# A change to a kernel

A Trainium2 kernel in raw Bass. Each change is traced through the code before it is run; then its result is given, and at the end why.

## The inputs

From the reference program:

~~~python
kernel_name = 'mk_conv_seq_d4_conv_nhwc768_r4_a6371a'
~~~

The reference program's inputs, by name, type and shape:

~~~text
x: float32 [4, 16, 16, 192]
L0_conv_norm1_g: float32 [192]
L0_conv_norm1_b: float32 [192]
L0_conv_qkv_w: float32 [192, 576]
L0_conv_qkv_b: float32 [576]
L0_conv_proj_w: float32 [192, 192]
L0_conv_proj_b: float32 [192]
L0_conv_rel_pos_h: float32 [27, 16]
L0_conv_rel_pos_w: float32 [27, 16]
L0_conv_norm2_g: float32 [192]
L0_conv_norm2_b: float32 [192]
L0_conv_mlp_w1: float32 [192, 768]
L0_conv_mlp_b1: float32 [768]
L0_conv_mlp_w2: float32 [768, 192]
L0_conv_mlp_b2: float32 [192]
L1_conv_wq: float32 [192, 576]
L1_conv_bq: float32 [576]
L1_conv_wk: float32 [192, 576]
L1_conv_bk: float32 [576]
L1_conv_wv: float32 [192, 576]
L1_conv_bv: float32 [576]
L1_conv_rel_pos_0: float32 [31, 48]
L1_conv_rel_pos_1: float32 [31, 48]
L1_conv_wo: float32 [576, 192]
L1_conv_bo: float32 [192]
L1_conv_ln1_scale: float32 [192]
L1_conv_ln1_offset: float32 [192]
L1_conv_ln2_scale: float32 [192]
L1_conv_ln2_offset: float32 [192]
L1_conv_w1: float32 [192, 768]
L1_conv_b1: float32 [768]
L1_conv_w2: float32 [768, 192]
L1_conv_b2: float32 [192]
L2_conv_g1: float32 [192]
L2_conv_beta1: float32 [192]
L2_conv_w_qkv: float32 [192, 576]
L2_conv_b_qkv: float32 [576]
L2_conv_w_proj: float32 [192, 192]
L2_conv_b_proj: float32 [192]
L2_conv_rel_pos_h: float32 [27, 16]
L2_conv_rel_pos_w: float32 [27, 16]
L2_conv_g2: float32 [192]
L2_conv_beta2: float32 [192]
L2_conv_w_fc1: float32 [192, 768]
L2_conv_b_fc1: float32 [768]
L2_conv_w_fc2: float32 [768, 192]
L2_conv_b_fc2: float32 [192]
L3_conv_w1: float32 [2, 8, 24, 24]
L3_conv_b1: float32 [2, 8, 24]
L3_conv_w2: float32 [2, 8, 24, 24]
L3_conv_b2: float32 [2, 8, 24]
~~~

## The kernel

This version passes the check below. Parts that the changes do not touch are left out, as marked.

~~~python
from contextlib import ExitStack
import numpy as np
import concourse.bass as bass
from concourse import mybir
F32 = mybir.dt.float32
F32R = mybir.dt.float32r
ALU = mybir.AluOpType
ACT = mybir.ActivationFunctionType
AX = mybir.AxisListType
NB, IMG, C = 4, 16, 192
TOK = IMG * IMG
NT = NB * TOK
TILES = NT // 128
CK = C // 2
HEADS, HALF = 12, 6
# ... lines 16 to 18 left out
EDGE = 14
INNER = EDGE * EDGE
HALF_IN = INNER // 2
RIGHT = IMG * (IMG - EDGE)
BORDER = IMG * IMG - INNER
EDGES = 2 * BORDER
FIRST_EDGE = NB * INNER
PAD_KEYS = INNER - (IMG - EDGE) ** 2
FIRST_PAD = FIRST_EDGE + EDGES
PROBS = 2 * FIRST_EDGE + 2 * EDGES + 4 * EDGES
WINDOWS = 6
FREQ = IMG // 2 + 1
MODES = IMG * FREQ
MT = MODES // 2
NBLK, BS = 8, C // 8
SHRINK = 0.01
class Layer:
    def __init__(self, index, head_dim, window, eps, gelu):
        self.index, self.hd, self.win, self.eps, self.gelu = index, head_dim, window, eps, gelu
        self.pads = IMG % window != 0
        self.dim = HEADS * head_dim
        self.scale = head_dim ** -0.5
# ... lines 41 to 47 stand in the diff
        self.npad = PAD_KEYS if self.pads else 0
        self.keys = NT + self.npad
        self.pc = self.npad // 2
        self.vtiles = 2 * NB + 2 if self.pads else TILES
        self.tiles = 1 if head_dim == 16 else 2
        self.ring = 6 if head_dim == 16 else 4
# ... lines 54 to 62 stand in the diff
        self.pv_heads = 4 if self.pads else 2
        self.pv_steps = 5 if self.pads else 4
        self.max_units = 6 if self.pads else 4
# ... lines 66 to 69 left out
LAYERS = [Layer(0, 16, 14, 1e-5, ACT.Gelu), Layer(1, 48, 16, 1e-5, ACT.Gelu_apprx_tanh),
          Layer(2, 16, 14, 1e-6, ACT.Gelu)]
def border():
    right = [(y, x, 0 if y < EDGE else 2) for y in range(IMG) for x in range(EDGE, IMG)]
    return right + [(y, x, 1) for y in range(EDGE, IMG) for x in range(EDGE)]
def key_constants(L):
# ... lines 76 to 82 stand in the diff
        hot[w - 1 - kw, :, 1, j] = 1
    if not L.pads:
        for j in range(TOK):
# ... lines 86 to 91 left out
        for i, (y, x, window) in enumerate(border()):
# ... lines 93 to 97 left out
    for kh in range(w):
        for kw in range(w):
# ... lines 100 to 102 left out
            if kw < real:
                masks[WINDOWS, j] = 1
            elif kh < real:
                masks[WINDOWS + 1, j] = 1
# ... lines 107 to 113 stand in the diff
            m[:WINDOWS, j] = -BIG
            m[b % 2 * 3 + window, j] = 0
            m[WINDOWS, j] = -BIG if window == 0 else 0
# ... lines 117 to 121 left out
    at = FIRST_EDGE + k * (EDGES + PAD_KEYS)
    return slice(at, at + EDGES)
def inner_keys(b, part=None):
    if part is None:
        return slice(b * INNER, (b + 1) * INNER)
    return slice(b * INNER + part * HALF_IN, b * INNER + (part + 1) * HALF_IN)
# ... lines 128 to 130 left out
def fourier():
# ... lines 132 to 137 left out
    inv = np.stack([(cos * weight).T, (-sin * weight).T])
    fwd = fwd.reshape(2, 128, 2 * MODES).transpose(1, 0, 2)
    inv = inv.reshape(2, 2, MT, TOK).transpose(2, 1, 0, 3)
    return np.ascontiguousarray(fwd, np.float32), np.ascontiguousarray(inv, np.float32)
class Count:
    def __init__(self, nc, ctx, name, per_layer, step=1):
        self.sem = ctx.enter_context(nc.semaphore(name))
        self.base = [sum(per_layer[:i]) for i in range(len(per_layer) + 1)]
        self.step = step
    def at(self, layer, i):
        return self.sem, self.step * (self.base[layer] + i + 1)
SLOTS = max(L.ring for L in LAYERS)
MAX_BANK, TR_BANK, O_BANK = (0, 1), 5, (6, 7)
def alternate(main, extra):
    taken = 0
    for i, step in enumerate(main):
# ... lines 154 to 161 left out
def first_chunk(L, heads):
# ... lines 163 to 165 left out
    for k, unit in enumerate(u for u in chunk_units(0) if u not in early):
        out.append((*unit, k % 4))
        if L.pads and unit == ("q", 0, 1):
            out.append(("split", 0, 0, 0))
    out += [("aug", h, 0, 0) for h in range(heads)]
    return out + [("v", t, 0, 4 + 2 * (t % 2)) for t in range(L.vtiles)]
# ... lines 172 to 182 stand in the diff
        values = [("pv", first, k, 0) for k in range(L.pv_steps)] if h and h % L.pv_heads == 0 else []
        for k in range(L.units):
            main.append((("scores", h, k, 0), 2 * INNER if k < NB else 2 * EDGES if k == NB else 4 * EDGES))
# ... lines 186 to 202 left out
    end = sum(wide for step, wide in main[:main.index((("scores", HEADS - 2, 0, 0), 2 * INNER))])
    spent, taken, turned = 0, 0, 1
    for step, wide in main:
# ... lines 206 to 214 left out
        if taken == len(maxima) and turned < HEADS and step[0] == "scores":
            out.append(("maxT", turned, 0, 0))
            turned += 1
        if step == ("scores", HEADS - 2, 1, 0):
# ... lines 219 to 225 stand in the diff
    out += first_chunk(L, L.per_chunk)
    units = [unit for c in range(1, L.chunks) for unit in chunk_units(c)]
    beside = [(*unit, 2 + k % 2) for k, unit in enumerate(units[:4 * L.tiles])]
# ... lines 229 to 235 left out
    waiting = list(range(upfront * L.per_chunk, HEADS))
    ready, scored = upfront * L.per_chunk, 0
    def lay_out_heads():
        while waiting and waiting[0] < ready and waiting[0] - L.ring < scored:
            out.append(("aug", waiting.pop(0), 0, 0))
    finished = []
    for h in range(0, HEADS, 2):
# ... lines 243 to 250 left out
        first = L.tiles - 1 if h else 4
        fill = extra[:first] + spread(maxima[:6], extra[first:]) + maxima[6:]
        for k, part in enumerate(finished):
            fill.insert(min(1 + 3 * k, len(fill)), part)
        for step, filled in alternate(main, fill):
# ... lines 256 to 260 left out
            else:
                out.append(step)
                if step[0] == "rw" and step[2] == 1:
                    ready = (step[1] + 1) * L.per_chunk
# ... lines 265 to 273 stand in the diff
            out.append(("weights", 0, 0, 0))
    out += finished
    assert not units and not waiting
    return out
def attention_steps(L):
    n = L.index
    out = []
# ... lines 281 to 288 stand in the diff
    out += [(step, m, 0, (m + 2) % 4) for m in range(2, FM) for step in ("up", "gelu")]
    out += [("down", t, 0, 4 + t % 4) for t in range(4)]
# ... lines 291 to 298 left out
    for L in LAYERS:
        for step, i, u, bank in attention_steps(L):
# ... lines 301 to 307 left out
def _build(nc, ctx, io, out):
    def sb(where, name, shape, dt=F32):
        return where.enter_context(nc.sbuf_tensor(name, shape, dt))
    def count(name, per_layer, step=1):
        return Count(nc, ctx, name, per_layer, step)
    X = sb(ctx, "X", [128, TILES, C])
    XNOS = sb(ctx, "XNOS", [128, TILES * C])
    XN = XNOS[:, :].rearrange("p (t c) -> p t c", t=TILES)
    OS = XNOS[:, 0:NT].rearrange("p (k t) -> p k t", k=2)
    XT = sb(ctx, "XT", [CK, 2, NT])
    IDN = sb(ctx, "IDN", [128, 128])
    STAT = sb(ctx, "STAT", [128, TILES, 6])
    MV = sb(ctx, "MV", [128, TILES, 2])
# ... lines 321 to 324 left out
    COL = [sb(ctx, f"COL{L.index}", [128, 8 + 2 * L.chunks + FM]) for L in LAYERS]
    SKB = [sb(ctx, f"SKB{L.index}", [CK, L.chunks]) for L in LAYERS]
    VB = [sb(ctx, f"VB{L.index}", [128, L.dim]) for L in LAYERS]
    B2 = [sb(ctx, f"B2_{L.index}", [128, C]) for L in LAYERS]
    RB = [sb(ctx, f"RB{L.index}", [CK, 2, L.rel, L.per_chunk]) for L in LAYERS]
    PS = ctx.enter_context(nc.psum_tensor("PS", [128, 8, 512], F32))
    mem = []
    for L in LAYERS:
# ... lines 333 to 336 left out
        attn = ExitStack()
        rw = L.per_chunk * L.win
        m["OT"] = sb(attn, f"OT{n}", [128, L.groups, NT])
        m["REL"] = sb(attn, f"REL{n}", [rw, 2, 2, NT] if L.tiles == 1 else [2 * rw, 2, NT], F32R)
        m["QHL"] = sb(attn, f"QHL{n}", [CK, 3 if L.pads else 2, NT], F32R)
        m["KHL"] = sb(attn, f"KHL{n}", [CK, 3 if L.pads else 2, L.keys], F32R)
        m["QA"] = sb(attn, f"QA{n}", [max(L.depth), L.tiles, L.ring, NT], F32R)
        m["KA"] = sb(attn, f"KA{n}", [max(L.depth), L.tiles, L.ring, L.keys], F32R)
# ... lines 345 to 353 stand in the diff
            m["k"] = sb(attn, f"KD{n}", [CK, NT])[:, :]
            m["PT"] = sb(attn, f"PT{n}", [128, 2, 2, NT])
            m["KC"] = sb(attn, f"KC{n}", [L.rows - L.rel_row, TOK])[:, :]
# ... lines 357 to 360 left out
        m["SUMS"] = sb(attn, f"SUMS{n}", [128, 2, L.per_group * NT // 128])
# ... lines 362 to 382 left out
    def per(f):
        return [f(L) for L in LAYERS] + [0]
    dve_step = ctx.enter_context(nc.semaphore("dve_step"))
# ... lines 386 to 388 left out
    wqkv_in = count("wqkv_in", [1, 1, 1, 0], 16)
    wp_in = count("wp_in", [1, 1, 1, 0], 16)
# ... lines 391 to 400 stand in the diff
    skb_done = count("skb_done", [1, 1, 1, 0])
    mean_var = count("mean_var", [4, 4, 4, 0])
# ... lines 403 to 421 left out
    maxT_done = count("maxT_done", [HEADS] * 3 + [0])
    max_row_in = [count(f"max_row_in{p}", per(lambda L: HALF * L.max_dmas), 16)
                  for p in (0, 1)]
# ... lines 425 to 435 stand in the diff
    up_psum = count("up_psum", [2 * FM] * 3 + [0])
    gelu_done = count("gelu_done", [2 * FM] * 3 + [0])
    down_psum = count("down_psum", [TILES] * 3 + [0])
# ... lines 439 to 460 left out
    def by_window(ap, b=NB):
        first = b * INNER
        edges = ap[:, first:first + b * BORDER].rearrange("r (b e) -> r b e", b=b)
        return (ap[:, 0:first].rearrange("r (b y x) -> r b y x", b=b, y=EDGE),
                edges[:, :, 0:RIGHT].rearrange("r b (y x) -> r b y x", y=IMG),
                edges[:, :, RIGHT:].rearrange("r b (y x) -> r b y x", x=EDGE))
    def by_place(ap):
        return ap[:, :, 0:EDGE, 0:EDGE], ap[:, :, :, EDGE:], ap[:, :, EDGE:, 0:EDGE]
    def rel_views(L, m, step, u, bank, low):
        axis, rows = int(step == "rw"), L.per_chunk * L.win
        if L.tiles == 2:
            p = slice(axis * rows, (axis + 1) * rows)
            tile, part = image(m["REL"][p, low, :]), slice(8 * u, 8 * u + 8)
# ... lines 474 to 483 left out
        src = PS[0:rows, bank, :].rearrange("r (x b y) -> r b y x", b=NB, x=8)
        if u == 0:
            return [(inner[:, :, :, 0:8], src[:, :, 0:EDGE, :]), (bottom[:, :, :, 0:8], src[:, :, EDGE:, :])]
# ... lines 487 to 493 stand in the diff
    @block.sync
    def _(sp):
        for tiles in (slice(0, TILES // 2), slice(TILES // 2, TILES)):
            sp.dma_start(X[:, tiles, :], io["x"].rearrange("(t p) c -> p t c", p=128)[:, tiles, :])\
                .then_inc(x_in[tiles.start > 0].sem, 16)
        for dst, src in ((IDN[:, :], io["idn"]), (EPS[:, :], io["eps"]), (COL[0][:, :], io["col0"])):
            sp.dma_start(dst, src).then_inc(first_in.sem, 16)
        def load_wqkv(n):
            sp.dma_start(WQKV[:, :, 0:3 * LAYERS[n].dim], io[f"wqkv{n}"]).then_inc(wqkv_in.sem, 16)
        def load_constants(L):
            n, m = L.index, mem[L.index]
            rows = L.rows - L.rel_row
            sp.dma_start(m["KC"], io[f"kc{n}"]).then_inc(masks_in.sem, 16)
            if L.pads:
                sp.dma_start(m["QM"], io["qm"]).then_inc(masks_in.sem, 16)
            sp.wait_ge(*masks_in.at(n, 1 if L.pads else 0))
            for s in range(L.ring):
                if L.pads:
                    sp.dma_start(raw(m["KA"][L.rel_row:L.rows, 0, s, :]), m["KC"]).then_inc(aug_const.sem, 16)
                    sp.dma_start(raw(m["QA"][L.mask_row:L.max_row, 0, s, :]), m["QM"]).then_inc(aug_const.sem, 16)
                else:
                    for tile, row, size in ((1, L.rel_row, rows), (0, 2 * L.hd, 2 * L.win)):
                        kdst = raw(m["KA"][row:row + size, tile, s, :])
# ... lines 517 to 522 stand in the diff
        for L in LAYERS:
            n = L.index
            for dst, src in ((RB[n][:, :, :, :], io[f"rb{n}"]), (VB[n][:, :], io[f"vb{n}"].partition_broadcast(128)),
                             (B2[n][:, :], io[f"b2_{n}"].partition_broadcast(128)),
                             (COL[n][:, :], io[f"col{n}"]))[:3 if n == 0 else 4]:
                sp.dma_start(dst, src).then_inc(const_in.sem, 16)
        load_proj(0)
        load_constants(LAYERS[0])
        for L, step, h, u, bank in all_steps():
            n, m = L.index, mem[L.index]
            if step == "aug":
                s, c, i = h % L.ring, h // L.per_chunk, h % L.per_chunk
                if h >= L.ring:
                    sp.wait_ge(*scores_psum.at(n, L.units * (h - L.ring + 1) - 1))
                hd, end = L.hd, L.tiles - 1
                mine = slice(i, None, L.per_chunk)
                sp.wait_ge(*q_lo.at(n, c))
# ... lines 540 to 544 left out
                for dst, src in moves:
                    sp.dma_start(raw(dst), raw(src)).then_inc(aug_in[s].sem, 16)
                sp.wait_ge(*k_lo.at(n, c))
# ... lines 548 to 552 left out
                for dst, src in moves:
                    sp.dma_start(raw(dst), raw(src)).then_inc(aug_in[s].sem, 16)
                sp.wait_ge(*rh_done.at(n, 2 * c + 1))
                sp.wait_ge(*rw_done.at(n, 2 * c + 1))
# ... lines 557 to 562 left out
                for dst, src in moves:
                    sp.dma_start(raw(dst), raw(src)).then_inc(aug_in[s].sem, 16)
            elif step == "maxT":
                s, p = h % L.ring, h % 2
                row = m["QA"][L.max_row:L.rows, L.tiles - 1, s, :]
                sp.wait_ge(*maxT_done.at(n, h))
# ... lines 569 to 573 left out
                for dst, src in moves:
                    sp.dma_start(raw(dst), raw(src)).then_inc(max_row_in[p].sem, 16)
            elif step == "weights":
                for wait in chunk_read(L, L.chunks - 1):
                    sp.wait_ge(*wait)
                sp.dma_start(m["W1"][:, :, :], io[f"w1_{n}"]).then_inc(mlp_in.sem, 16)
                sp.dma_start(m["W2"][:, :, :], io[f"w2_{n}"]).then_inc(mlp_in.sem, 16)
            elif step == "sums":
# ... lines 582 to 588 stand in the diff
                    .then_inc(inv_stored.sem, 16)
            elif step == "divide":
                if h == 0 and L.pads:
                    sp.wait_ge(*k_lo.at(n, L.chunks - 1))
                sp.wait_ge(*inv_stored.at(n, h))
                sp.dma_start(m["OT"][:, h, :], inverses(L, h).unsqueeze(1).broadcast_to([L.per_group, L.slot, NT]))\
                    .then_inc(inv_in.sem, 16)
            elif step == "proj" and h == 0 and u == 0:
                if n + 1 < len(LAYERS):
                    sp.wait_ge(*rw_done.at(n, 2 * L.chunks - 1))
                    load_wqkv(n + 1)
            elif step == "ln" and h == 1 and u == 1:
                sp.wait_ge(*x_mid.at(n, TILES - 1))
                if n + 1 == len(LAYERS):
                    for dst, src in ((FW[:, :, :], io["fwd"]), (GI[:, :, :, :], io["inv"]),
                                     (WS[:, :, :, :, :], io["ws"]), (SB1[:, :, :], io["sb1"]),
                                     (SB2[:, :, :, :], io["sb2"].partition_broadcast(MT))):
                        sp.dma_start(dst, src).then_inc(spectral_in.sem, 16)
                else:
                    load_constants(LAYERS[n + 1])
            elif step == "down" and h == TILES - 1 and n + 1 < len(LAYERS):
                sp.wait_ge(*x_end.at(n, TILES - 1))
                load_proj(n + 1)
        for half in range(2):
            t = TILES // 2
            sp.wait_ge(*y_done.at(3, (half + 1) * t - 1))
            sp.dma_start(out[half * t * 128:(half + 1) * t * 128, :].rearrange("(t p) c -> p t c", p=128),
                         Y[:, half * t:(half + 1) * t, :]).then_inc(y_out.sem, 16)
        sp.wait_ge(*y_out.at(3, 1))
    @block.gpsimd
    def _(pool):
        def prepare(L):
            n, m = L.index, mem[L.index]
# ... lines 622 to 634 stand in the diff
                nc.gpsimd.memset(m["BV"][:, :, L.hd + 1:], 0.0)
                nc.gpsimd.memset(m["BV"][:, :, L.hd:L.hd + 1], 1.0)
                nc.gpsimd.tensor_copy(m["BV"][:, :, 0:L.hd],
# ... lines 638 to 640 left out
        for L, step, i, u, bank in all_steps():
            n, m = L.index, mem[L.index]
            if step in ("q", "k") and u == 1 and not (L.pads and step == "q"):
                part, done, hi_done, lo_done = (m["QHL"], q_done, q_hi, q_lo) if step == "q" else \
# ... lines 645 to 651 left out
                nc.gpsimd.tensor_copy(part[:, 0, :], m[step]).then_inc(hi_done.sem, 1)
# ... lines 653 to 657 left out
            elif step == "turn" and i == 0 and L.pads:
                pool.wait_ge(*xt_done.at(n, 2 * u + 1))
                for k in range(2):
                    for dst, src in zip(by_window(m["XP"][:, k, :]), by_place(image(XT[:, k, :]))):
                        ins = nc.gpsimd.tensor_copy(dst[:, 2 * u:2 * u + 2], src[:, 2 * u:2 * u + 2])
                ins.then_inc(xp_done.sem, 1)
# ... lines 664 to 668 left out
            elif step == "ln" and i == 1:
                pool.wait_ge(*xn_done.at(n, TILES + 4 * u + 3))
                for t in range(4 * u, 4 * u + 4):
                    ins = nc.gpsimd.tensor_tensor(X[:, t, :], X[:, t, :], B2[n][:, :], ALU.add)
# ... lines 673 to 687 left out
    def _(act):
        act.wait_ge(*first_in.at(0, 2))
        for L, step, i, u, bank in all_steps():
# ... lines 691 to 704 left out
            elif step in ("q", "k"):
# ... lines 706 to 709 left out
                dst = m[step][:, u * 512:(u + 1) * 512]
# ... lines 711 to 713 left out
                else:
                    if i == 0 and u == 0:
                        act.wait_ge(*skb_done.at(n, 0))
                    pieces = [(dst, PS[0:CK, bank, :])]
                    if L.pads and u == 1:
                        here = FIRST_PAD - 512
                        pieces = [(m["k"][:, 512:FIRST_PAD], PS[0:CK, bank, 0:here]),
                                  (m["k"][:, edge_keys(1)], PS[0:CK, bank, here:])]
                    for dst, src in pieces:
                        ins = nc.scalar.activation(dst, src, ACT.Identity, bias=SKB[n][:, i:i + 1], scale=L.scale)
                    ins.then_inc(k_done.sem, 1)
            elif step in ("rh", "rw"):
# ... lines 726 to 729 left out
                for dst, src in rel_views(L, m, step, u, bank, 0):
                    ins = nc.scalar.activation(dst, src, ACT.Copy)
                ins.then_inc((rh_hi_done if step == "rh" else rw_hi_done).sem, 1)
            elif step == "scores":
                h, k = i, u
# ... lines 735 to 740 stand in the diff
                                      (EDGES, 2 * FIRST_EDGE, 2 * EDGES) if k == 4 else
                                      (L.pc, 2 * FIRST_EDGE + 2 * EDGES, 4 * EDGES))
                    dst, src = m["PT"][0:size, h % 4, at:at + wide], PS[0:size, bank, 0:wide]
                else:
                    if h >= 2:
                        act.wait_ge(*pv_done.at(n, L.pv_steps * (h // 2 - 1) + 2 * (k // 2) + 1))
                    dst, src = m["PT"][:, h % 2, k % 2, (k // 2) * 512:(k // 2 + 1) * 512], PS[:, bank, :]
                act.wait_ge(*scores_psum.at(n, j))
                nc.scalar.activation(dst, src, ACT.Exp).then_inc(probs_done.sem, 1)
            elif step == "copy_o":
                act.wait_ge(*pv_done.at(n, (i + 1) * L.per_group // L.pv_heads * L.pv_steps - 1))
                if i:
                    act.wait_ge(*o_done.at(n, 2 * i - 1))
                elif L.pads:
                    act.wait_ge(*q_lo.at(n, L.chunks - 1))
                for k in range(2):
                    pieces = [(OS[:, k, :], PS[:, O_BANK[k], :])]
                    if L.pads:
                        pieces = zip(by_place(OS[:, k, :].rearrange("p (b y x) -> p b y x", b=2, y=IMG)),
                                     by_window(PS[:, O_BANK[k], :], 2))
                    for dst, src in pieces:
                        ins = nc.scalar.activation(dst, src, ACT.Copy)
                    ins.then_inc(o_copied.sem, 1)
            elif step == "gelu":
# ... lines 765 to 767 left out
                nc.scalar.activation(m["HT"][:, i, u * 512:(u + 1) * 512], PS[:, bank, :], L.gelu,
                                     bias=COL[n][:, b1:b1 + 1]).then_inc(gelu_done.sem, 1)
# ... lines 770 to 776 left out
        for u in range(8):
            cc, r, half = u // 4, u // 2 % 2, u % 2
            act.wait_ge(*s1_psum.at(3, u))
            nc.scalar.activation(O1[:, cc, r, half * 2 * MODES:(half + 1) * 2 * MODES], PS[0:CK, u, 0:2 * MODES],
                                 ACT.Relu, bias=SB1[:, cc, r:r + 1]).then_inc(s1_done.sem, 1)
    @block.vector
    def _(dve):
        steps = [0]
        def link(ins):
            steps[0] += 1
            ins.then_inc(dve_step, 1)
            dve.wait_ge(dve_step, steps[0])
        dve.wait_ge(*first_in.at(0, 2))
        for L, step, i, u, bank in all_steps():
            n, m = L.index, mem[L.index]
            if step == "ln":
                s, tiles = i, range(4 * u, 4 * u + 4)
                if n + s == 0:
                    dve.wait_ge(*x_in[u].at(0, 0))
                for t in tiles:
# ... lines 797 to 800 left out
                    ins = nc.vector.bn_stats(STAT[:, t, :], X[:, t, :])
                link(ins)
                for t in tiles:
                    ins = nc.vector.bn_aggr(MV[:, t, :], STAT[:, t, :])
                ins.then_inc(mean_var.sem, 1)
                dve.wait_ge(*mean_var.at(n, 2 * s + u))
# ... lines 807 to 813 stand in the diff
                for t in tiles:
                    nc.vector.tensor_scalar(XN[:, t, :], X[:, t, :], MV[:, t, 0:1], RSTD[:, t:t + 1],
                                            ALU.subtract, ALU.mult).then_inc(xn_done.sem, 1)
            elif step == "v":
# ... lines 818 to 820 left out
                    dve.wait_ge(*const_in.at(0, 10))
                dve.wait_ge(*v_psum.at(n, t))
# ... lines 823 to 832 stand in the diff
                    dve.wait_ge(*const_in.at(0, 10))
                nc.vector.tensor_scalar(SKB[n][:, :], COL[n][0:CK, 8 + L.chunks:8 + 2 * L.chunks], L.scale,
                                        None, ALU.mult).then_inc(skb_done.sem, 1)
            elif step == "split":
# ... lines 837 to 842 left out
                for k in range(3):
                    ins = nc.vector.tensor_copy(hi[k], src[k])
                ins.then_inc(q_hi.sem, 1)
                dve.wait_ge(*q_hi.at(n, i))
                nc.vector.tensor_copy(m["QHL"][:, 2, :], m["QHL"][:, 0, :].bitcast(F32))
                for k in range(3):
                    ins = nc.vector.tensor_tensor(lo[k], src[k], hi[k].bitcast(F32), ALU.subtract)
                ins.then_inc(q_lo.sem, 1)
            elif step == "k" and u == 0 and L.pads:
                if i:
                    dve.wait_ge(*k_lo.at(n, i - 1))
                nc.vector.tensor_scalar(m["k"][:, FIRST_PAD:FIRST_PAD + PAD_KEYS],
                                        COL[n][0:CK, 8 + L.chunks + i:9 + L.chunks + i].broadcast_to([CK, PAD_KEYS]),
                                        L.scale, None, ALU.mult).then_inc(pad_keys.sem, 1)
            elif step in ("rh", "rw"):
                hi_done, done = (rh_hi_done, rh_done) if step == "rh" else (rw_hi_done, rw_done)
                dve.wait_ge(*hi_done.at(n, 2 * i + u))
                for (lo, src), (hi, _) in zip(rel_views(L, m, step, u, bank, 1), rel_views(L, m, step, u, bank, 0)):
                    ins = nc.vector.tensor_tensor(lo, src, hi.bitcast(F32), ALU.subtract)
                ins.then_inc(done.sem, 1)
            elif step == "max":
# ... lines 864 to 866 left out
                if not L.pads:
                    dst, src = nm[:, 2 * u:2 * u + 2], PS[:, bank, :].rearrange("p (a k) -> p a k", a=2)
                elif u < NB:
                    dst = nm[0:HALF_IN, 2 * u:2 * u + 2]
                    src = PS[0:HALF_IN, bank, 0:2 * INNER].rearrange("p (a k) -> p a k", a=2)
                else:
                    dst, src = nm[0:EDGES, 4 + u:5 + u], PS[0:EDGES, bank, 0:EDGES + PAD_KEYS]
                nc.vector.tensor_reduce(dst, src, AX.X, ALU.max, negate=True).then_inc(max_done.sem, 1)
                if u == L.max_units - 1:
                    if h == 0:
                        dve.wait_ge(*hl_zero.at(n, 0))
# ... lines 878 to 884 left out
                    for full, hi, lo in parts:
                        ins = nc.vector.tensor_copy(hi, full)
                    ins.then_inc(max_hi.sem, 1)
                    dve.wait_ge(*max_hi.at(n, h))
                    for full, hi, lo in parts:
                        ins = nc.vector.tensor_tensor(lo, full, hi.bitcast(F32), ALU.subtract)
                    ins.then_inc(max_lo.sem, 1)
# ... lines 892 to 898 left out
            elif step == "inverse":
                dve.wait_ge(*sums_in.at(n, i))
# ... lines 901 to 906 stand in the diff
            elif step == "down":
                if i % 4 == 0:
                    dve.wait_ge(*x_biased.at(n, i // 4))
                dve.wait_ge(*down_psum.at(n, i))
                nc.vector.tensor_tensor(X[:, i, :], X[:, i, :], PS[:, bank, 0:C], ALU.add).then_inc(x_end.sem, 1)
# ... lines 912 to 934 left out
        for t in range(TILES):
            dve.wait_ge(*inv_psum.at(3, t))
            nc.vector.tensor_tensor(Y[:, t, :], X[:, t, :], PS[:, t, 0:C], ALU.add).then_inc(y_done.sem, 1)
    @block.tensor
    def _(pe):
        free_by = {}
        def claim(bank, event):
            if bank in free_by:
                pe.wait_ge(*free_by[bank])
            free_by[bank] = event
        def mm(dst, lhsT, rhs, start, stop, loose=False):
            return nc.tensor.matmul(dst, lhsT, rhs, start=start, stop=stop, skip_group_check=loose)
        pe.wait_ge(*first_in.at(0, 2))
        for L, step, i, u, bank in all_steps():
            n, m, D = L.index, mem[L.index], L.dim
            if step == "turn":
                s = i
                for k in range(2):
                    claim(bank + k, xt_done.at(n, 4 * s + 2 * u + k))
                    for t in range(4):
                        pe.wait_ge(*xn_done.at(n, TILES * s + 4 * u + t))
# ... lines 956 to 958 left out
            elif step == "v":
                t, rows = i, v_rows(L, i)
                pe.wait_ge(*(xp_done.at(n, 1) if L.pads else xt_done.at(n, 2 * (t // 4) + 1)))
                wide = min(D, 288)
                for g in range(D // wide):
                    claim(bank + g, v_done.at(n, t))
                    for k in range(2):
# ... lines 966 to 972 stand in the diff
                                  WQKV[:, k, 2 * D + g * wide:2 * D + (g + 1) * wide], k == 0, k == 1)
                last.then_inc(v_psum.sem, 1)
            elif step in ("q", "k"):
                c, part = i, int(step == "k")
# ... lines 977 to 979 left out
                tokens = m["XP"] if permuted else XT
# ... lines 981 to 985 left out
            elif step in ("rh", "rw"):
# ... lines 987 to 991 left out
                rows = L.per_chunk * L.win
# ... lines 993 to 1000 left out
            elif step == "max":
                h, s, j = i, i % L.ring, L.max_units * i + u
                bank = MAX_BANK[j % 2]
                if u == 0:
                    pe.wait_ge(*aug_at(L, h))
                    pe.wait_ge(*aug_const.at(n, const_rows[n] - 1))
                claim(bank, max_done.at(n, j))
                if not L.pads:
                    for a in range(2):
                        k = 2 * u + a
                        for tile in range(2):
                            deep = L.depth[0] if tile == 0 else L.max_row
                            last = mm(PS[:, bank, a * TOK:(a + 1) * TOK],
                                      m["QA"][0:deep, tile, s, k * 128:(k + 1) * 128],
                                      m["KA"][0:deep, tile, s, u * TOK:(u + 1) * TOK], tile == 0, tile == 1)
# ... lines 1016 to 1023 stand in the diff
                              m["KA"][0:L.max_row, 0, s, at:at + EDGES + PAD_KEYS], True, True)
                last.then_inc(max_psum.sem, 1)
# ... lines 1026 to 1043 left out
                                      m["KA"][0:deep, tile, s, k0:k0 + 128],
                                      m["QA"][0:deep, tile, s, b * TOK:(b + 1) * TOK],
# ... lines 1046 to 1060 left out
                                  m["QA"][0:L.rows, 0, s, FIRST_EDGE:NT], True, True)
                last.then_inc(scores_psum.sem, 1)
            elif step == "pv":
# ... lines 1064 to 1070 stand in the diff
                     for h in pair for k in range(2)}
                if not L.pads:
                    b = u
# ... lines 1074 to 1079 left out
                elif u < NB:
                    b = u
                    pe.wait_ge(*probs_done.at(n, L.units * pair[-1] + u))
                    for kc in range(2):
# ... lines 1084 to 1090 stand in the diff
                    if i == 0:
                        pe.wait_ge(*pad_values.at(n, 0))
                    for e in range(2):
# ... lines 1094 to 1102 left out
                last.then_inc(pv_done.sem, 1)
            elif step == "proj":
                t = i
                if t == 0 and u == 0:
                    pe.wait_ge(*wp_in.at(n, 0))
# ... lines 1108 to 1114 stand in the diff
                if u:
                    last.then_inc(proj_psum.sem, 1)
            elif step == "up":
# ... lines 1118 to 1134 left out
        pe.wait_ge(*x_end.at(2, TILES - 1))
        for bank in range(8):
# ... lines 1137 to 1170 left out
def _pack(inputs):
# ... lines 1172 to 1175 left out
    def rows(w, parts):
# ... lines 1177 to 1182 left out
    for L, (prefix, keys) in zip(LAYERS, names):
        n = L.index
        g1, o1, g2, o2, rh, rw, wp, bp, w1, b1, w2, b2 = (f(prefix + k) for k in keys.split())
# ... lines 1186 to 1194 left out
        at = 0
        for v, parts in ((g1, CK), (o1, CK), (g2, CK), (o2, CK), (bqkv[:2 * L.dim], CK), (b1, 128)):
            c = cols(v, parts)
# ... lines 1198 to 1205 stand in the diff
            rb[:, i, 1, :, i] = rw.T
        arrays |= {f"col{n}": col, f"wqkv{n}": rows(wqkv, CK), f"wp{n}": place.reshape(128, L.groups, C),
                   f"rb{n}": rb.reshape(CK, 2, L.rel, L.per_chunk), f"w1_{n}": rows(w1, CK),
# ... lines 1209 to 1214 left out
    per = CK // BS
# ... lines 1216 to 1235 left out
~~~

## The check

Each version is built for the chip and then run in the instruction-level simulator with its race detector on. The run must end, and the outputs must be finite and agree with the reference within bounds. A version can fail by a data race, a semaphore race, a deadlock, NaN or inf, wrong values, a read of memory that it has not written, or a refusal by the build. The simulator fills memory that was never written with NaN and refuses most reads of bytes that still belong to an earlier tile. The race detector takes semaphore waits and drains, with what follows from them, as order. Queue order serves between TensorE's matmuls and transposes, except in the row-tile case below; on another engine it does not order a compute instruction's write after an earlier compute instruction's read, whatever the distance. It also counts as data races, when nothing orders them, two engines on one PSUM bank and 32-partition quadrant, reads included; two matmuls from different row tiles of one tiling mode into one bank and quadrant; and two Pool instructions in which different Q7 cores both read or both write the same 16 partitions, the cores being counted from each operand's start partition. A wait on an engine's compute instruction covers its earlier compute instructions. Most reads of SBUF or PSUM bytes last written under another tensor's name are refused, padding included.

## Change 1, to the kernel above

~~~diff
--- before.py
+++ after.py
@@ -41,7 +41,10 @@
         self.per_chunk = CK // head_dim
         self.chunks = HEADS // self.per_chunk
         self.slot = 32 if head_dim == 16 else 64
-        self.vcol = 32 if head_dim == 16 else 49
+        self.vcol = 32 if head_dim == 16 else 50
+        self.spans = ((0, 0, 16),) if head_dim == 16 else ((1, 0, 31), (33, 31, 48))
+        self.ones = slice(16, 17) if head_dim == 16 else slice(0, 33, 32)
+        self.sum_row = self.ones.start
         self.per_group = 128 // self.slot
         self.groups = HEADS // self.per_group
         self.rel = 2 * window - 1
@@ -54,9 +57,9 @@
         parts = 2 if self.tiles == 1 else 1
         self.rel_row = 3 * head_dim if self.tiles == 1 else head_dim
         self.mask_row = self.rel_row + 2 * parts * window
-        self.max_row = self.mask_row + (WINDOWS + 2 if self.pads else 0)
-        self.rows = self.max_row + 2
-        self.depth = (self.rows,) if self.tiles == 1 else (2 * head_dim + 2 * window, self.rows)
+        self.max_row = 126
+        self.rows = 128
+        self.depth = (self.rows,) * self.tiles
         self.aug_dmas = 3 if self.tiles == 1 else 6
         self.score_banks, self.unit_banks = ((2, 3, 4), (5,)) if self.tiles == 1 else ((2, 3), (4, 5))
         self.units = 6 if self.pads else 4
@@ -76,7 +79,7 @@
     w, parts = L.win, 2 if L.tiles == 1 else 1
     n = L.keys if L.pads else TOK
     hot = np.zeros((w, parts, 2, n), np.float32)
-    masks = np.zeros((WINDOWS + 2 if L.pads else 0, n), np.float32)
+    masks = np.zeros((L.max_row - L.mask_row, n), np.float32)
     ones = np.ones((2, n), np.float32)
     def place(j, kh, kw):
         hot[w - 1 - kh, :, 0, j] = 1
@@ -107,7 +110,7 @@
             j += 1
     return np.ascontiguousarray(np.concatenate([hot.reshape(-1, n), masks, ones]))
 def query_masks():
-    m = np.zeros((WINDOWS + 2, NT), np.float32)
+    m = np.zeros((LAYERS[0].max_row - LAYERS[0].mask_row, NT), np.float32)
     for b in range(NB):
         for i, (_, _, window) in enumerate(border()):
             j = edge_queries(b // 2).start + b % 2 * BORDER + i
@@ -172,11 +175,13 @@
 def windowed_attention(L):
     out = first_chunk(L, L.ring)
     later = chunk_units(1)
-    out += [(*unit, 2 + k % 2) for k, unit in enumerate(later[:4])]
     ahead = 2
-    out += [("max", 0, k, 0) for k in range(L.max_units)]
-    out += [("max", 1, k, 0) for k in range(2)] + [("maxT", 0, 0, 0)]
-    out += [("max", 1, k, 0) for k in range(2, L.max_units)]
+    for j in range(ahead * L.max_units):
+        out.append(("max", j // L.max_units, j % L.max_units, 0))
+        if j % 3 == 0:
+            out.append((*later[j // 3], 2 + j // 3 % 2))
+        if j == L.max_units + 1:
+            out.append(("maxT", 0, 0, 0))
     main, late = [], []
     for h in range(HEADS):
         first = h - L.pv_heads
@@ -219,7 +224,7 @@
             out.append(("weights", 0, 0, 0))
     g = L.groups - 1
     out += [("pv", HEADS - L.pv_heads, k, 0) for k in range(L.pv_steps)]
-    return out + [("copy_o", g, 0, 0), ("sums", g, 0, 0), ("inverse", g, 0, 0), ("divide", g, 0, 0)]
+    return out + [("norm", k, 0, 0) for k in range(2)]
 def whole_attention(L):
     out = []
     upfront = L.tiles
@@ -265,9 +270,12 @@
                     lay_out_heads()
         if (h + 2) % L.per_group == 0:
             g = h // L.per_group
-            out.append(("copy_o", g, 0, 0))
-            out.append(("sums", g, 0, 0))
-            finished = [("inverse", g, 0, 0), ("divide", g, 0, 0)]
+            if g < L.groups - 1:
+                out.append(("copy_o", g, 0, 0))
+                out.append(("sums", g, 0, 0))
+                finished = [("inverse", g, 0, 0), ("divide", g, 0, 0)]
+            else:
+                finished = [("norm", k, 0, 0) for k in range(2)]
         else:
             finished = []
         if h == HEADS - 2:
@@ -281,8 +289,8 @@
     if n == 0:
         out += [("ln", 0, 0, 0), ("turn", 0, 0, 0), ("ln", 0, 1, 0)]
     out += windowed_attention(L) if L.pads else whole_attention(L)
-    out += [("proj", t, 0, t) for t in range(TILES)]
-    out += [("proj", t, 1, t) for t in range(4)] + [("ln", 1, 0, 0)]
+    out += [("proj", t, 0, t) for t in range(6)]
+    out += [("proj", t, 1, t) for t in range(4)] + [("ln", 1, 0, 0)] + [("proj", t, 0, t) for t in (6, 7)]
     out += [("proj", t, 1, t) for t in range(4, TILES)] + [("turn", 1, 0, 0), ("ln", 1, 1, 0)]
     out += [("up", m, 0, 4 + m) for m in range(2)] + [("turn", 1, 1, 2)]
     out += [("gelu", m, 0, 4 + m) for m in range(2)]
@@ -345,9 +353,9 @@
         if L.pads:
             m["q"] = XNOS[0:CK, 0:NT]
             m["k"] = m["OT"][0:CK, :, :].rearrange("p g t -> p (g t)")[:, 0:L.keys]
-            m["PT"] = sb(attn, f"PT{n}", [EDGES, 4, PROBS])
+            m["PT"] = sb(attn, f"PT{n}", [128, 4, PROBS])
             m["XP"] = m["PT"][0:CK, 2:4, 0:NT]
-            m["KC"], m["QM"] = m["PT"][0:L.rows - L.rel_row, 0, 0:L.keys], m["PT"][0:WINDOWS + 2, 1, 0:NT]
+            m["KC"], m["QM"] = m["PT"][0:L.rows - L.rel_row, 0, 0:L.keys], m["PT"][0:L.max_row - L.mask_row, 1, 0:NT]
             m["BV"] = sb(attn, f"BV{n}", [L.pc, HEADS, L.slot])
         else:
             m["q"] = sb(attn, f"QD{n}", [CK, NT])[:, :]
@@ -391,10 +399,11 @@
     mlp_in = count("mlp_in", [2, 2, 2, 0], 16)
     masks_in = count("masks_in", per(lambda L: 2 if L.pads else 1), 16)
     spectral_in = count("spectral_in", [0, 0, 0, 5], 16)
-    const_rows = per(lambda L: L.ring * 2)
+    const_rows = per(lambda L: L.ring * (2 if L.pads else 3))
     aug_const = count("aug_const", const_rows, 16)
     xp_done = count("xp_done", per(lambda L: 2 if L.pads else 0))
     hl_zero = count("hl_zero", [1, 1, 1, 0])
+    pt_zero = count("pt_zero", per(lambda L: 1 if L.pads else 0))
     v_ones = count("v_ones", [1, 1, 1, 0])
     pad_values = count("pad_values", per(lambda L: 1 if L.pads else 0))
     pad_keys = count("pad_keys", per(lambda L: L.chunks if L.pads else 0))
@@ -425,11 +434,12 @@
     scores_psum = count("scores_psum", per(lambda L: HEADS * L.units))
     probs_done = count("probs_done", per(lambda L: HEADS * L.units))
     pv_done = count("pv_done", per(lambda L: HEADS // L.pv_heads * L.pv_steps))
-    o_copied = count("o_copied", per(lambda L: 2 * L.groups))
-    one_group = per(lambda L: L.groups)
+    o_copied = count("o_copied", per(lambda L: 2 * L.groups - 2))
+    one_group = per(lambda L: L.groups - 1)
     sums_in, inv_stored, inv_in = (count(x, one_group, 16) for x in ("sums_in", "inv_stored", "inv_in"))
     sums_inv = count("sums_inv", one_group)
-    o_done = count("o_done", per(lambda L: 2 * L.groups))
+    o_done = count("o_done", per(lambda L: 2 * L.groups - 2))
+    o_last = count("o_last", [2, 2, 2, 0])
     proj_psum = count("proj_psum", [TILES] * 3 + [0])
     x_mid = count("x_mid", [TILES] * 3 + [0])
     x_biased = count("x_biased", [2] * 3 + [0])
@@ -487,7 +497,7 @@
         return [(inner[:, :, :, 8:], src[:, :, 0:EDGE, 0:EDGE - 8]), (right, src[:, :, :, EDGE - 8:]),
                 (bottom[:, :, :, 8:], src[:, :, EDGE:, 0:EDGE - 8])]
     def v_rows(L, t):
-        return 128 if not L.pads else HALF_IN if t < 2 * NB else EDGES
+        return EDGES if L.pads and t >= 2 * NB else 128
     def raw(ap):
         return ap.bitcast(F32) if ap.dtype == F32R else ap
     block = ctx.enter_context(nc.Block())
@@ -517,6 +527,10 @@
                         sp.dma_start(kdst.rearrange("r (b t) -> r b t", b=NB),
                                      m["KC"][0:size, :].unsqueeze(1).broadcast_to([size, NB, TOK]))\
                             .then_inc(aug_const.sem, 16)
+                    zeros = m["KC"][2 * L.win:rows - 2, :]
+                    sp.dma_start(raw(m["QA"][L.mask_row:L.max_row, 1, s, :]).rearrange("r (b t) -> r b t", b=NB),
+                                 zeros.unsqueeze(1).broadcast_to([L.max_row - L.mask_row, NB, TOK]))\
+                        .then_inc(aug_const.sem, 16)
         def load_proj(n):
             sp.dma_start(mem[n]["WP"][:, :, :], io[f"wp{n}"]).then_inc(wp_in.sem, 16)
         load_wqkv(0)
@@ -582,7 +596,7 @@
                 sp.wait_ge(*o_copied.at(n, 2 * h + 1))
                 if h:
                     sp.wait_ge(*sums_inv.at(n, h - 1))
-                sp.dma_start(m["SUMS"][:, 0, :], OS[L.hd::L.slot, :, :]).then_inc(sums_in.sem, 16)
+                sp.dma_start(m["SUMS"][:, 0, :], OS[L.sum_row::L.slot, :, :]).then_inc(sums_in.sem, 16)
             elif step == "inverse":
                 sp.wait_ge(*sums_inv.at(n, h))
                 sp.dma_start(inverses(L, h).rearrange("g (p c) -> (g p) c", p=L.slot), m["SUMS"][:, 1, :])\
@@ -622,13 +636,17 @@
             if n:
                 pool.wait_ge(*x_mid.at(n - 1, TILES - 1))
             nc.gpsimd.memset(m["HL"][:, :, :].bitcast(F32), 0.0).then_inc(hl_zero.sem, 1)
+            if L.pads:
+                pool.wait_ge(*hl_zero.at(n, 0))
+                nc.gpsimd.memset(m["PT"][96:128, :, 0:2 * FIRST_EDGE], 0.0).then_inc(pt_zero.sem, 1)
+                pool.wait_ge(*pt_zero.at(n, 0))
             v = m["V"][:, :, 0:HEADS * L.vcol].rearrange("p t (h d) -> p t h d", h=HEADS)
             for t in range(L.vtiles):
-                if L.vcol > L.hd + 1:
+                if L.pads:
                     nc.gpsimd.memset(v[:, t, :, L.hd + 1:], 0.0)
                 if L.slot > L.vcol:
                     nc.gpsimd.memset(m["V"][:, t, HEADS * L.vcol:], 0.0)
-                ins = nc.gpsimd.memset(v[:, t, :, L.hd:L.hd + 1], 1.0)
+                ins = nc.gpsimd.memset(v[:, t, :, L.ones], 1.0)
             ins.then_inc(v_ones.sem, 1)
             if L.pads:
                 pool.wait_ge(*const_in.at(0, 10))
@@ -735,6 +753,8 @@
                 j = L.units * h + k
                 bank = L.score_banks[j % len(L.score_banks)]
                 if L.pads:
+                    if h == 0 and k == 0:
+                        act.wait_ge(*pt_zero.at(n, 0))
                     if h >= 4:
                         act.wait_ge(*pv_done.at(n, L.pv_steps * ((h - 4) // L.pv_heads) + min(k, 4)))
                     size, at, wide = ((HALF_IN, 2 * k * INNER, 2 * INNER) if k < 4 else
@@ -807,7 +827,7 @@
                 dve.wait_ge(*std_done.at(n, 2 * s + u))
                 link(nc.vector.reciprocal(RSTD[:, 4 * u:4 * u + 4], STD[:, 4 * u:4 * u + 4]))
                 if s == 1 and u == 0:
-                    dve.wait_ge(*o_done.at(n, 2 * L.groups - 1))
+                    dve.wait_ge(*o_done.at(n, 2 * L.groups - 3))
                 if 2 * n + s:
                     last = 4 * s + 2 * u + 1 - 4
                     dve.wait_ge(*(xt_psum.at(n, last) if s else xt_psum.at(n - 1, last + 8)))
@@ -823,10 +843,11 @@
                 nh, rows = HEADS if L.hd == 16 else HEADS // 2, v_rows(L, t)
                 v = m["V"][0:rows, t, 0:HEADS * L.vcol].rearrange("p (h d) -> p h d", h=HEADS)
                 for g in range(HEADS // nh):
-                    ins = nc.vector.tensor_tensor(
-                        v[:, g * nh:(g + 1) * nh, 0:L.hd],
-                        PS[0:rows, bank + g, 0:nh * L.hd].rearrange("p (h d) -> p h d", h=nh),
-                        VB[n][0:rows, g * nh * L.hd:(g + 1) * nh * L.hd].rearrange("p (h d) -> p h d", h=nh), ALU.add)
+                    src = PS[0:rows, bank + g, 0:nh * L.hd].rearrange("p (h d) -> p h d", h=nh)
+                    bias = VB[n][0:rows, g * nh * L.hd:(g + 1) * nh * L.hd].rearrange("p (h d) -> p h d", h=nh)
+                    for at, first, end in L.spans:
+                        ins = nc.vector.tensor_tensor(v[:, g * nh:(g + 1) * nh, at:at + end - first],
+                                                      src[:, :, first:end], bias[:, :, first:end], ALU.add)
                 ins.then_inc(v_done.sem, 1)
             elif step == "q" and i == 0 and u == 0:
                 if n:
@@ -901,6 +922,22 @@
                 if i:
                     dve.wait_ge(*inv_stored.at(n, i - 1))
                 nc.vector.reciprocal(m["SUMS"][:, 1, :], m["SUMS"][:, 0, :]).then_inc(sums_inv.sem, 1)
+            elif step == "norm":
+                dve.wait_ge(*pv_done.at(n, HEADS // L.pv_heads * L.pv_steps - 1))
+                o = PS[:, O_BANK[i], :]
+                turned = m["PT"][:, 0, i * 1024:i * 1024 + 1024] if L.pads else m["PT"][:, i, 0, :]
+                sums, rows = turned[:, 0:512].rearrange("p (b c) -> p b c", c=32), turned[:, 512:]
+                inv = m["SUMS"][:, 0, i * 16:(i + 1) * 16] if L.pads else m["SUMS"][:, i, 0:16]
+                link(nc.vector.transpose(turned[:, 0:512], o))
+                link(nc.vector.reciprocal(inv, sums[:, :, L.sum_row]))
+                link(nc.vector.transpose(rows, inv.unsqueeze(2).broadcast_to([128, 16, 32])))
+                pieces = [(m["OT"][:, L.groups - 1, i * 512:(i + 1) * 512], o, rows)]
+                if L.pads:
+                    pieces = zip(by_place(pieces[0][0].rearrange("p (b y x) -> p b y x", b=2, y=IMG)),
+                                 by_window(o, 2), by_window(rows, 2))
+                for dst, src, by in pieces:
+                    ins = nc.vector.tensor_tensor(dst, src, by, ALU.mult)
+                ins.then_inc(o_last.sem, 1)
             elif step == "proj" and u == 1:
                 dve.wait_ge(*proj_psum.at(n, i))
                 nc.vector.tensor_tensor(X[:, i, :], X[:, i, :], PS[:, bank, 0:C], ALU.add).then_inc(x_mid.sem, 1)
@@ -966,7 +1003,7 @@
                         if not L.pads:
                             tokens = XT[:, k, t * 128:(t + 1) * 128]
                         elif t < 2 * NB:
-                            tokens = m["XP"][:, k, t * HALF_IN:(t + 1) * HALF_IN]
+                            tokens = m["XP"][:, k, t * HALF_IN:t * HALF_IN + 128]
                         else:
                             tokens = m["XP"][:, k, edge_queries(t - 2 * NB)]
                         last = mm(PS[0:rows, bank + g, 0:wide], tokens,
@@ -1016,8 +1053,8 @@
                 elif u < NB:
                     for part in range(2):
                         last = mm(PS[0:HALF_IN, bank, part * INNER:(part + 1) * INNER],
-                                  m["QA"][0:L.mask_row, 0, s, inner_keys(u, part)],
-                                  m["KA"][0:L.mask_row, 0, s, inner_keys(u)], True, True)
+                                  m["QA"][0:L.max_row, 0, s, inner_keys(u, part)],
+                                  m["KA"][0:L.max_row, 0, s, inner_keys(u)], True, True)
                 else:
                     at = FIRST_EDGE if u == NB else FIRST_PAD
                     last = mm(PS[0:EDGES, bank, 0:EDGES + PAD_KEYS], m["QA"][0:L.max_row, 0, s, edge_queries(u - NB)],
@@ -1064,7 +1101,8 @@
                 pair = range(i, i + L.pv_heads)
                 if i % L.per_group == 0 and u == 0:
                     for k in range(2):
-                        claim(O_BANK[k], o_copied.at(n, 2 * (i // L.per_group) + k))
+                        g = i // L.per_group
+                        claim(O_BANK[k], o_copied.at(n, 2 * g + k) if g < L.groups - 1 else o_last.at(n, k))
                 if i == 0 and u == 0:
                     pe.wait_ge(*v_done.at(n, L.vtiles - 1))
                 o = {(h, k): PS[h % L.per_group * L.slot:(h % L.per_group + 1) * L.slot, O_BANK[k], :]
@@ -1084,7 +1122,7 @@
                         at = (2 * b + kc) * INNER
                         for h in pair:
                             last = mm(o[h, b // 2][:, (b % 2) * INNER:(b % 2 + 1) * INNER], values(L, 2 * b + kc, h),
-                                      m["PT"][0:HALF_IN, h % 4, at:at + INNER],
+                                      m["PT"][:, h % 4, at:at + INNER],
                                       b % 2 == 0 and kc == 0, kc == 1, True)
                 else:
                     pe.wait_ge(*probs_done.at(n, L.units * pair[-1] + L.units - 1))
@@ -1108,7 +1146,7 @@
                 if u == 0:
                     claim(bank, x_mid.at(n, t))
                 groups = (L.groups - 1,) if u else range(L.groups - 1)
-                pe.wait_ge(*o_done.at(n, 2 * groups[-1] + t // 4))
+                pe.wait_ge(*(o_last.at(n, t // 4) if u else o_done.at(n, 2 * groups[-1] + t // 4)))
                 for g in groups:
                     last = mm(PS[:, bank, 0:C], m["OT"][:, g, t * 128:(t + 1) * 128], m["WP"][:, g, :],
                               g == 0, g == L.groups - 1)
@@ -1198,8 +1236,10 @@
             col[:parts, at:at + c.shape[1]] = c
             at += c.shape[1]
         place = np.zeros((L.per_group, L.slot, L.groups, C), np.float32)
-        place[:, :L.hd] = wp.reshape(L.groups, L.per_group, L.hd, C).transpose(1, 2, 0, 3)
-        place[0, L.hd, 0] = bp
+        heads = wp.reshape(L.groups, L.per_group, L.hd, C).transpose(1, 2, 0, 3)
+        for row, first, end in L.spans:
+            place[:, row:row + end - first] = heads[:, first:end]
+        place[0, L.sum_row, 0] = bp
         rb = np.zeros((L.hd, L.per_chunk, 2, L.rel, L.per_chunk), np.float32)
         for i in range(L.per_chunk):
             rb[:, i, 0, :, i] = rh.T
~~~

### Trace

1. Hunks in order.
 - Layer: `vcol` 50 for hd 48, `spans`, `ones`, `sum_row`; `max_row = 126`, `rows = 128`, `depth`.
 - Constants: `masks` and `query_masks` grow to `max_row - mask_row` rows.
 - Schedule: four `later` units interleaved with 12 max steps; last group's copy_o/sums/inverse/divide become two `norm` steps; proj 6 and 7 (u=0) move behind `ln`.
 - PT gets 128 partitions; KC and QM views get taller.
 - Semaphores: `const_rows`, new `pt_zero` and `o_last`; `o_copied`, `one_group`, `o_done` shrink.
 - `v_rows` 128; zero DMA into QA; SUMS DMA row.
 - Pool: PT memset, V memsets; ACT wait on `pt_zero`; DVE ln wait, V spans, `norm`.
 - PE: 128-token V tiles, `max_row` depth, claim of O banks, pv over 128 rows, proj wait; packing of WP.

2. Row arithmetic, padded layers: rel_row 48, mask_row 48+2·2·14 = 104, max_row 126. KC has 56+22+2 = 80 rows, equal to `rows - rel_row` = 80. QM has 22 rows. Layer 1: mask_row 48+32 = 80; KC has 32+46+2 = 80 rows. Tile 0 takes KC[0:32] into rows 96:128, so depth 128 as before. Tile 1 KA takes rows 48:128.

3. Are QA rows 80:126 of layer 1 written before a 126-deep matmul reads them? `zeros = m["KC"][2 * L.win:rows - 2, :]` is rows 32:78, 46 rows, matching 80:126. That is a third DMA per slot, and `const_rows` is ring·3 = 12. PE does `pe.wait_ge(*aug_const.at(n, const_rows[n] - 1))`, the full count, so partial completions cannot satisfy it. The rows are disjoint from the aug rows below 80 and the max rows 126:128.

4. Does the 126-deep inner max of padded layers change values? The rows 104:126 of QA come from `query_masks`, where the printed assignments sit at `edge_queries` columns; inner queries stay 0 there. Key masks are finite, so the added product is 0.

5. The interleaved schedule: j = 0,3,6,9 emits later[0..3] on banks 2,3,2,3; maxT 0 follows j = 7, the same place as before (after max (1,1)). PE max alternates banks 0 and 1 on DVE's `max_done`; the later units claim 2 and 3. DVE and ACT read the same list order, so the consumers meet the units in production order. The DVE wait `k_lo.at(n, i - 1)` for k concerns chunk 0, whose units precede all maxima. The XP readers among these four are all before the first scores step, and exp into PT slots 2 and 3 follows `scores_psum`, which covers earlier PE reads. No cycle appears. The body of `chunk_units` is left out.

6. PT zeroing: Pool memsets PT[96:128, :, 0:1568] after waiting `hl_zero`, then waits `pt_zero` before V's memsets. The memset starting at partition 96 uses other cores for those partitions than a start at 0, so both waits matter and both stand. KC is rows 0:80, QM 0:22, XP 0:96: all disjoint. Exp writes rows 0:98, overlapping 96 and 97; ACT waits `pt_zero.at(n, 0)` at h 0, k 0. Layer 2 value: base 1, so the wait is for 2.

7. Does layer 2's memset hit layer 1's live bytes? It follows `x_mid.at(n - 1, TILES - 1)`, which follows all layer 1 attention, `norm` included, by o_last, proj and proj_psum. Overlap with MLP buffers depends on allocations left out; printed code already DMAs KC and QM into PT slots 0 and 1 at that same point, but slots 2 and 3 are not shown by that line. OT, REL, QHL and KHL precede PT in the stack and take 12288+16384+12288+14592 bytes. HT, 24576, W1, 6144, and W2, 4608, would fit there. That placement is probable, not printed.

8. pv over 128 rows: the columns reach (2·3+1)·196+196 = 1568, exactly the zeroed width. V rows 98:128 must be finite. V tile 7 takes tokens 686:814 of XP, within 1024 and covered by `xp_done.at(n, 1)`; DVE writes 128 rows with VB's 128. The columns 16 and 17:32 come from Pool memsets over all partitions. Zero times finite gives zero. The edge tiles keep EDGES rows.

9. Layer 1 V layout: ones at columns 0 and 32, data 1:32 (31 values) and 33:50 (17 values), 48 in all. Pool and DVE columns are disjoint. A 64-wide slice beyond 50 meets the next head or the zeroed tail; `place` has zero rows there. Bias row `place[0, L.sum_row, 0]` meets sum times inverse, 1. The SUMS DMA `OS[0::64]` takes two rows. Growth is small.

10. `norm` algebra. A 32×32 blockwise transpose puts o[32q+c, 32b+r] at partition 32q+r, block b, column c. Taking column `sum_row` gives each token's sum; for slot 64, rows 0 and 32 both hold the sum, so both quadrants work. The broadcast inverse transposed yields 1/sum at token 32b+c' on every row of the quadrant. The Trainium skill states the Vector transpose works in 32×32 blocks, which is exactly what is used. The output is 2-D and the input [128,16,32]; the sizes agree at 512. Whether the builder accepts unlike ranks is not stated.

11. `norm` order. The wait on the last `pv_done` (11 in layer 1's count of 24 is not it: 12/2·4−1 = 23; padded 12/4·5−1 = 14) covers all PE reads of PT, and through them the exps. Each of the three dependent steps is linked by `dve_step`, which the skill requires for same-engine read-after-write. SUMS[:, 0] was read by an earlier reciprocal; the first link covers it. SUMS[:, 1] in layer 1 for i=1 was read by the inverse-store DMA; SP starts `inv_in` only after `inv_stored`, and the divide's wait line is left out but must precede its use of OT. The tensor_tensor has one PSUM input. by_window(…, 2) spans 392+120 = 512.

12. OT's last group: m["k"] covers flat columns 0:1216, below group 2's 2048, so no conflict.

13. Counts and banks. o_done has 2·groups−2 increments; proj u=0 waits to index 2(groups−2)+1 = 2·groups−3, the last. ln uses the same. O banks 6 and 7 are claimed with `o_last.at(n, k)`, so proj 6 and 7 wait for the norm of that very bank. Proj 0:6 use banks 0 to 5. DVE's ln needs x_mid 0..3, whose u=1 matmuls precede the moved proj steps: no cycle. Each bank's u=1 accumulation still follows its u=0 start.

14. Weighing: no fault followed to a failure. The riskiest new access is the 128-row pv read of PT rows 98:128, closed by `act.wait_ge(*pt_zero.at(n, 0))` and the later `probs_done` wait on PE. What remains is the broadcast transpose's acceptance and unprinted aliasing. The forecast is that it passes.

Verdict before the run: it passes the check (chance of passing: 80 in 100).

### Result

The version failed with a data race.

~~~text
RaceCondition: Single-core race (core 0)
WRITE(SUMS1) without proper synchronization with prior op READ(SUMS1) that updates inv_stored to 112, but this WRITE only waited on inv_stored >= 96. The prior op is SDMA packets on HWDGE queue of SP (qSPDynamicHW) engines 0,1,2,3,4,5,6,7,8,9,10,11,12,13,14,15 (#212 on engine 0).
Prior Instruction I-435 :  SP DMACopy wait:S[sums_inv]>=7 out=[dt.float32@inverses_set+8192:[[16, 128], [1, 16]]] in=[dt.float32@SUMS1_set+16:[[32, 128], [1, 16]]] queue=qSPDynamicHW mode=Copy oob_is_err=True cce_op=AluOpType.bypass single_packet=False ant_dge_precooked=True  update:S[inv_stored]+=16
Current Instruction I-2754 : DVE Reciprocal wait:S[dve_step]>=22 out=[dt.float32@SUMS1_set+16:[[32, 128], [1, 16]]] in=[dt.float32@PT1_set+2048:[[4096, 128], [32, 16]]]  update:S[dve_step]++1
~~~

## Trying a fix

The earlier operation is SP's `inverse` DMA of layer 1, group 4: it reads `m["SUMS"][:, 1, :]` and brings `inv_stored` to 112, since layer 0 has two groups on this path and group 4 is the seventh store. The later one is the `norm` reciprocal for i = 1, whose `inv` is `m["SUMS"][:, i, 0:16]`, the same 16 columns. DVE's last wait on that count, in `inverse` for group 4, is `inv_stored.at(n, 3)`, or 96. Neither `pv_done` nor `link` orders the SDMA read. The new `m["SUMS"]` choice set this off; step 11 met the pair but relied on a left-out `divide` wait. DVE must have the full count of the last store before reusing the row. A wait at the head of `norm` supplies it. Padded layers write only row 0, which no store reads.

~~~diff
--- before.py
+++ after.py
@@ -925,4 +925,5 @@
             elif step == "norm":
                 dve.wait_ge(*pv_done.at(n, HEADS // L.pv_heads * L.pv_steps - 1))
+                dve.wait_ge(*inv_stored.at(n, L.groups - 2))
                 o = PS[:, O_BANK[i], :]
                 turned = m["PT"][:, 0, i * 1024:i * 1024 + 1024] if L.pads else m["PT"][:, i, 0, :]
~~~

`inv_stored.at(1, 4)` is 112, the value that the reading DMA posts, so the reciprocal follows that read. No count or allocation changes. SP's last `inverse` step stands before `norm` in layer 1's list and needs nothing from `norm`, so no cycle appears; in padded layers this order is likely, resting partly on left-out lines. The main risk is a fault hidden behind this one, such as aliasing by layer 2's PT memset. Chance of passing: 82 in 100.

The patched version passed the check.

The run confirms that the wait in `norm` removes the race and that no deadlock or hidden fault follows in the simulator; the patched version was not run on a chip. The wait cures the fault. It is wider than the hazard, as it also stands before `norm` 0 and in padded layers, which do not need it. Another place would be `inv`: in layer 1 both halves could use row 0 of `SUMS`.

## Why change 1 failed

The deciding rule, from the DMA page of the Trainium skill, is that only the full completion count shows that a DMA has finished; SP's own waits order DVE only if DVE waits, directly or through another engine's later event, for something that SP does after them. In the passing kernel the last group ran `inverse` with i = 5, whose `inv_stored.at(n, i - 1)` covered group 4's store before the slice was overwritten. The change dropped that step. A chip lacks this order too: a late store could send wrong inverses.

The trace in hindsight. Step 11 named the exact pair and then closed it with an order on SP and on whichever engine divides, which it assumed to reach DVE's write. The printed `norm` block has no such wait.

The indirect path fails as well. The remaining `copy_o` of group 4 waits for `o_done.at(n, 2 * i - 1)`, index 7, which is group 3. The `copy_o` of group 5, which waited on group 4, was removed. Step 13 counted the shrunken semaphores but never asked which waits had left with the removed steps, and step 14 ranked the PT read as riskiest.

To carry over. When a change replaces the last trip of a buffer-reusing sequence with new code, list the waits that trip carried and check that the writing engine has waited, directly or through a later event that it waits for, for the full completion count of the last DMA that reads the buffer.
